# A change to a kernel

A Trainium2 kernel in raw Bass. Each change is traced through the code before it is run; then its result is given, and at the end why.

## The inputs

The reference program's inputs, by name, type and shape:

~~~text
x: float32 [2, 512, 128]
ctx_1024: float32 [2, 32, 128]
mask_BxS2_bf1: bool [2, 32]
g_xattn: float32 [1]
g_ffn: float32 [1]
L0_xattn_ln_x_g: float32 [128]
L0_xattn_ln_x_b: float32 [128]
L0_xattn_ln_l_g: float32 [128]
L0_xattn_ln_l_b: float32 [128]
L0_xattn_qn_g: float32 [64]
L0_xattn_kn_g: float32 [64]
L0_xattn_Wq: float32 [128, 1024]
L0_xattn_Wkv: float32 [128, 2048]
L0_xattn_Wout: float32 [1024, 128]
L0_xattn_bout: float32 [128]
L0_ffn_kernel_router_DE: float32 [128, 8]
L0_ffn_kernel_gating_EDF: float32 [8, 128, 256]
L0_ffn_kernel_up_EDF: float32 [8, 128, 256]
L0_ffn_kernel_down_EFD: float32 [8, 256, 128]
~~~

## The kernel

This version passes the check below. Parts that the changes do not touch are left out, as marked.

~~~python
from contextlib import ExitStack
import concourse.bass as bass
from concourse import mybir
P = 128
F32 = mybir.dt.float32
F32R = mybir.dt.float32r
F16 = mybir.dt.float16
BF16 = mybir.dt.bfloat16
U8 = mybir.dt.uint8
ALU = mybir.AluOpType
ACT = mybir.ActivationFunctionType
AX_X = mybir.AxisListType.X
LN_EPS = 1e-5
RMS_EPS = 1e-8
V_SCALE = 32.0
MASKED = 1e30
def flamingo_gated_block(nc, x, ctx_in, mask, g_xattn, g_ffn, ln_x_g, ln_x_b, ln_l_g, ln_l_b, qn_g, kn_g,
                         Wq, Wkv, Wout, bout, router, w_gate, w_up, w_down, out):
    B, N, D = x.shape
    C = ctx_in.shape[1]
    DH = qn_g.shape[0]
    INNER = Wq.shape[1]
    H = INNER // DH
    HG = 4
    NG = H // HG
    GC = HG * DH
    QT = N // P
    T = B * QT
    KEYS = N + C
    UNIT = QT * HG
    UNITS = B * NG
    ITEMS = UNITS * UNIT
    PER = B * UNIT
    KSTEPS = HG + 1
    TILES = QT + 1
    E, _, F = w_gate.shape
    FC = F // P
    W3 = 3 * GC
    with ExitStack() as ctx:
        def sb(name, shape, dt):
            return ctx.enter_context(nc.sbuf_tensor(name, shape, dt))
        def ps(name, shape, dt):
            return ctx.enter_context(nc.psum_tensor(name, shape, dt))
        def sem(name):
            return ctx.enter_context(nc.semaphore(name))
# ... lines 46 to 83 left out
        LNW = B * N + (B - 1) * C + P
        lnT_hi = sb("lnT_hi", [P, LNW], F32R)
        lnT_lo = sb("lnT_lo", [P, LNW], F32R)
        squares = [sb(f"squares{k}", [P, 512], F32) for k in range(2)]
        sumsq = sb("sumsq", [P, 2, 8], F32)
        meansq = sb("meansq", [P, 2, 8], F32)
        rms_l = sb("rms_l", [P, 2, 8], F32)
        rms_e = sb("rms_e", [P, 2, 8], F32)
# ... lines 92 to 101 left out
        NM, SUMS, RAW, SPLIT = 4, 4, 4, 4
# ... lines 103 to 136 left out
        z_ok, zT_ok, lnT_ok, lnhi_ok, lnlo_ok = sem("z_ok"), sem("zT_ok"), sem("lnT_ok"), sem("lnhi_ok"), sem("lnlo_ok")
        qk_mm, sq_ok, ss_ok, ms_ok, rl_ok, re_ok = (sem(n) for n in
                                                   ("qk_mm", "sq_ok", "ss_ok", "ms_ok", "rl_ok", "re_ok"))
        rms_step, norm_ok, gain_ok, qkhi_ok, qklo_ok = (sem(n) for n in
                                                        ("rms_step", "norm_ok", "gain_ok", "qkhi_ok", "qklo_ok"))
        qkT_ok, qkst_ok, v_mm, vhi_ok, vlo_ok = (sem(n) for n in ("qkT_ok", "qkst_ok", "v_mm", "vhi_ok", "vlo_ok"))
        ksw_ok, vbd_ok = sem("ksw_ok"), sem("vbd_ok")
        s_ok, max_ok, exp_ok, pT_ok, raw_ok, phi_ok, plo_ok, pv_ok = (sem(n) for n in (
            "s_ok", "max_ok", "exp_ok", "pT_ok", "raw_ok", "phi_ok", "plo_ok", "pv_ok"))
        pack_ok, den_ok, o_ok = sem("pack_ok"), sem("den_ok"), sem("o_ok")
        oT_mm, oTa_ok, oTv_ok, y_mm, x1t_ok, x1_ok = (sem(n) for n in
                                                      ("oT_mm", "oTa_ok", "oTv_ok", "y_mm", "x1t_ok", "x1_ok"))
        gates_in = sem("gates_in")
        gate_ok, wr_ok = sem("gate_ok"), sem("wr_ok")
        z2_ok, z2T_ok, x2T_ok, x2hi_ok, x2lo_ok, logit_ok = (sem(n) for n in (
            "z2_ok", "z2T_ok", "x2T_ok", "x2hi_ok", "x2lo_ok", "logit_ok"))
        rt_step, rt_exp_in, rt_exp, w_ok = sem("rt_step"), sem("rt_exp_in"), sem("rt_exp"), sem("w_ok")
        wsp_hi, wsp_lo, g_mm, u_mm, th_ok, gt_ok, hid_ok, d_mm, y_ok = (sem(n) for n in (
            "wsp_hi", "wsp_lo", "g_mm", "u_mm", "th_ok", "gt_ok", "hid_ok", "d_mm", "y_ok"))
        out_ok = sem("out_ok")
        def need(eng, s, i, per, c):
            if isinstance(i, int):
                if per * i + c > 0:
                    eng.wait_ge(s, per * i + c)
            else:
                eng.wait_ge(s, i * per + max(c, 1))
        FIRST = 9
        QK_SLOT = [-7, -4, -1, 2, 5]
        V_SLOT = [2, 5, 8, 11, 14]
        T_SLOT = [s + 7 for s in QK_SLOT]
        FIRST_QK = [s - UNIT + 3 for s in range(TILES)]
        first_shift = {id(QK_SLOT): FIRST_QK, id(T_SLOT): [s + 5 for s in FIRST_QK],
                       id(V_SLOT): [s + 7 for s in FIRST_QK]}
        WEIGHTS = [-6, -5, -4]
        BATCH1 = -8
        def is_first(i, u):
            return isinstance(i, int) and B * i + u == 0
        def qk_bank(i, u, t):
            return (scores[1][:, 512:1024], scores[0][:, 0:512], scores[0][:, 512:1024], scores[1][:, 0:512],
                    proj_qk[:, :])[t] if is_first(i, u) else proj_qk[:, :]
        def turn_bank(i, u, t):
            return ((attn_o, turned)[t % 2] if is_first(i, u) else proj_v)[:, :].bitcast(F16)
        def is_item(i, n):
            return not isinstance(i, int) or 0 <= PER * i + n < ITEMS
        def units_at(i, n):
            for u, s in ((n // UNIT + 1, n % UNIT), (n // UNIT + 2, n % UNIT - UNIT)):
                if s >= QK_SLOT[0] and (not isinstance(i, int) or 0 <= B * i + u < UNITS):
                    yield u, s
        def tiles_at(i, n, slots, lag):
            for u, s in units_at(i, n):
                for t, at in enumerate(slots):
                    if is_first(i, u):
                        at = first_shift[id(slots)][t] + UNIT
                    if at + lag == s:
                        yield u, t, TILES * u + t
        def run_slots(eng, slot):
            for n in range(FIRST_QK[0], FIRST):
                slot(0, n)
            with eng.Fori(0, NG - 1) as i:
                for n in range(FIRST, FIRST + PER):
                    slot(i, n)
            for n in range(FIRST, PER + 8):
                slot(NG - 1, n)
        def rows_cols(t):
            return (C, GC) if t == 0 else (P, 0)
        def steps_of(i, n):
            k = KSTEPS * (n // HG) + n % HG
            if n % HG == 0 and is_item(i, n - 1):
                yield k - 1, True
            if is_item(i, n):
                yield k, False
        KP = KSTEPS * PER // HG
        TP = TILES * B
        GP = PER // HG
        CH_B0A, CH_CTX, CH_B0B, CH_B1A, CH_B1B, CH_2A, CH_2B = range(7)
        CHAIN_ROWS = [P, B * C, P, P, P, P, P]
        CHAIN_COLS = [QT, 1, QT, QT, QT, QT, QT]
        XPER = 2 * B * FC
        XFIRST = 6
        XSLOTS = E * B * FC
        def is_slot(i, n):
            return not isinstance(i, int) or 0 <= XPER * i + n < XSLOTS
        def run_expert_slots(eng, slot):
            for n in range(-2, XFIRST):
                slot(0, n)
            with eng.Fori(0, E // 2 - 1) as i:
                for n in range(XFIRST, XFIRST + XPER):
                    slot(i, n)
            for n in range(XFIRST, XPER + 4):
                slot(E // 2 - 1, n)
        def expert_of(n):
            return n // 4, (n % 4) // FC, n % FC
        block = ctx.enter_context(nc.Block())
        @block.sync
        def _(sp):
            x_v = x.rearrange("b (t p) d -> p (b t) d", p=P)
            sp.dma_start(x_sb[:, 0:QT, :], x_v[:, 0:QT, :]).then_inc(x_in, 16)
            wq_v = Wq.rearrange("d (g c) -> d g c", g=NG)
            wkv_v = Wkv.rearrange("d (k g c) -> d k g c", k=2, g=NG)
            w_v = wqkv[:, :].rearrange("p (g k c) -> p g k c", g=NG, k=3)
            for k, g in enumerate((ln_l_g, ln_l_b, ln_x_g, ln_x_b)):
                sp.dma_start(gains[:, k:k + 1], g.unsqueeze(1)).then_inc(gains_in, 16)
            sp.dma_start(w_v[:, 0, 0, :], wq_v[:, 0, :]).then_inc(w0_in, 16)
            sp.dma_start(w_v[:, 0, 1:3, :], wkv_v[:, :, 0, :]).then_inc(w0_in, 16)
            sp.dma_start(x_sb[:, QT:T, :], x_v[:, QT:T, :]).then_inc(x_in2, 16)
            sp.dma_start(head_gains[:, 0, :], qn_g.partition_broadcast(P)).then_inc(gains_in, 16)
            sp.dma_start(head_gains[:, 1, :], kn_g.partition_broadcast(P)).then_inc(gains_in, 16)
            sp.dma_start(mask_u8[:, :], mask.rearrange("b c -> (b c)").unsqueeze(0)).then_inc(gains_in, 16)
            sp.dma_start(w_v[:, 1:NG, 0, :], wq_v[:, 1:NG, :]).then_inc(w_in, 16)
            sp.dma_start(w_v[:, 1:NG, 1, :], wkv_v[:, 0, 1:NG, :]).then_inc(w_in, 16)
            sp.dma_start(w_v[:, 1:NG, 2, :], wkv_v[:, 1, 1:NG, :]).then_inc(w_in, 16)
            sp.dma_start(bout_b[:, :], bout.partition_broadcast(P)).then_inc(rest_in, 16)
            sp.dma_start(wr[:, :], router).then_inc(rest_in, 16)
            sp.dma_start(wout[:, :, :], Wout.rearrange("(c p) d -> p c d", p=P)).then_inc(rest_in, 16)
            sp.dma_start(wg[:, :].rearrange("p (e f) -> p e f", e=E), w_gate.rearrange("e d f -> d e f")).then_inc(moe_in, 16)
            sp.dma_start(wu[:, :].rearrange("p (e f) -> p e f", e=E), w_up.rearrange("e d f -> d e f")).then_inc(moe_in, 16)
            sp.dma_start(wd[:, :].rearrange("p (e c d) -> p e c d", e=E, c=FC),
                         w_down.rearrange("e (c p) d -> p e c d", p=P)).then_inc(moe_in, 16)
            def slot(i, n):
                for u, t, tau in tiles_at(i, n, V_SLOT, 1):
                    if t == 0:
                        if isinstance(i, int):
                            need(sp, vlo_ok, i, TP, tau + 1)
                        else:
                            need(sp, o_ok, i, GP, QT * (u - 1))
                        for h in range(HG):
                            sp.dma_start(
                                v_bd[u % B][C * h:C * (h + 1), :, DH * h:DH * (h + 1)],
                                v_ctx[u % B][:, h, :, :]).then_inc(vbd_ok, 16)
                for u, t, tau in tiles_at(i, n, T_SLOT, 1):
                    if t == TILES - 1:
                        need(sp, qkst_ok, i, TP, tau + 1)
                        sp.dma_start(k_sw[u % B][0:DH, :, :], k_st[u % B][DH:P, :, :]).then_inc(ksw_ok, 16)
                        sp.dma_start(k_sw[u % B][DH:P, :, :], k_st[u % B][0:DH, :, :]).then_inc(ksw_ok, 16)
            sp.wait_ge(const_ok, 1)
            run_slots(sp, slot)
            out_v = out.rearrange("b (t p) d -> p (b t) d", p=P)
            for half in range(B):
                sp.wait_ge(y_ok, (E - 1) * B * QT + (half + 1) * QT)
                sp.dma_start(out_v[:, half * QT:(half + 1) * QT, :], x1[:, half * QT:(half + 1) * QT, :]).then_inc(out_ok, 16)
            sp.wait_ge(out_ok, 16 * B)
        @block.gpsimd
        def _(pool):
            nc.gpsimd.memset(ident[:, :], 0.0).then_inc(const_z, 1)
            nc.gpsimd.memset(ones_row[:, :], 1.0)
            for e in range(E):
                nc.gpsimd.memset(falling[:, e:e + 1], float(E - e))
            pool.wait_ge(const_z, 1)
            nc.gpsimd.affine_select(out=ident[:, :], in_=ident[:, :], compare_op=ALU.not_equal, fill=1.0, base=0,
                                    pattern=[[-1, P]], channel_multiplier=1).then_inc(ident_h_ok, 1)
            for part in (lnT_hi, lnT_lo):
                nc.gpsimd.memset(part[:, B * (N + C):LNW].bitcast(F32), 0.0)
            for k in range(2):
                nc.gpsimd.memset(qk_hl[k][:, :, :, :], 0.0)
            for k in range(B):
                last = nc.gpsimd.memset(v_bd[k][:, :, :], 0.0)
            last.then_inc(const_ok, 1)
            def weights_lo(g):
                pool.wait_ge(whi_ok, g + 1)
                cols = slice(g * W3, (g + 1) * W3)
                nc.gpsimd.tensor_tensor(wqkv_lo[:, cols], wqkv[:, cols], wqkv_hi[:, cols].bitcast(F32),
                                        ALU.subtract).then_inc(wlo_ok, 1)
            weights_lo(0)
            pool.wait_ge(head_gain_ok, 1)
            def slot(i, n):
                if isinstance(i, int) and i == 0 and n - 5 in WEIGHTS:
                    weights_lo(1 + WEIGHTS.index(n - 5))
                for u, t, tau in tiles_at(i, n, QK_SLOT, 3):
                    if t:
                        need(pool, norm_ok, i, TP, tau + 1)
                        q = qk[tau % 2][:, 0:GC].rearrange("p (h d) -> p h d", d=DH)
                        nc.gpsimd.tensor_tensor(q, q, head_gain[:, :].unsqueeze(1).broadcast_to([P, HG, DH]),
                                                ALU.mult).then_inc(gain_ok, 1)
                for u, t, tau in [x for lag in (4, 5) for x in tiles_at(i, n, QK_SLOT, lag)
                                  if is_first(i, x[0]) == (lag == 4)]:
                    rows, c0 = rows_cols(t)
                    need(pool, qkhi_ok, i, TP, tau + 1)
                    hl = qk_hl[tau % 2]
                    nc.gpsimd.tensor_tensor(
                        hl[0:rows, c0 // DH:8, 1, :], qk[tau % 2][0:rows, c0:512].rearrange("p (h d) -> p h d", d=DH),
                        hl[0:rows, c0 // DH:8, 0, :], ALU.subtract).then_inc(qklo_ok, 1)
                for k, is_ctx in steps_of(i, n - 3):
                    w = P if is_ctx else 512
                    need(pool, phi_ok, i, KP, k + 1)
                    need(pool, pv_ok, i, KP, k + 1 - SPLIT)
                    nc.gpsimd.tensor_tensor(p_lo[k % SPLIT][:, 0:w], p_raw[k % RAW][:, 0:w], p_hi[k % SPLIT][:, 0:w],
                                            ALU.subtract).then_inc(plo_ok, 1)
            run_slots(pool, slot)
            def expert_slot(i, n):
                e, half, c = expert_of(n + 2)
                if (n + 2) % 4 == 0 and is_slot(i, n + 2):
                    need(pool, wsp_hi, i, 4, 2 * e + 2)
                    need(pool, u_mm, i, XPER, 4 * (e - 1))
                    for k, w in enumerate((wg, wu)):
                        nc.gpsimd.tensor_tensor(wgu_lo[e % 2][:, k * F:(k + 1) * F], w[:, bass.ds(i * (2 * F) + e * F, F)],
                                                wgu_hi[e % 2][:, k * F:(k + 1) * F].bitcast(F32),
                                                ALU.subtract).then_inc(wsp_lo, 1)
            run_expert_slots(pool, expert_slot)
        @block.scalar
        def _(act):
# ... lines 337 to 343 left out
            def rsqrt_start(c):
                r, n = CHAIN_ROWS[c], CHAIN_COLS[c]
                act.wait_ge(var_ok, c + 1)
                nc.scalar.activation(ln_l[0:r, c, 0:n], ln_v[0:r, c, 0:n], ACT.Ln).then_inc(lnl_ok, 1)
                act.wait_ge(lnl_ok, c + 1)
                nc.scalar.activation(ln_e[0:r, c, 0:n], ln_l[0:r, c, 0:n], ACT.Exp, scale=-0.5).then_inc(lne_ok, 1)
            def weights_hi(g):
                act.wait_ge(w0_in if g == 0 else w_in, 32 if g == 0 else 48)
                nc.scalar.copy(wqkv_hi[:, g * W3:(g + 1) * W3], wqkv[:, g * W3:(g + 1) * W3]).then_inc(whi_ok, 1)
# ... lines 353 to 358 left out
            def with_gain(k, bank, cols, g):
                act.wait_ge(zT_ok, k + 1)
                w = cols.stop - cols.start
                nc.scalar.activation(lnT[:, cols], bank[:, 0:w], ACT.Identity, scale=gains[:, g:g + 1],
                                     bias=gains[:, g + 1:g + 2]).then_inc(lnT_ok, 1)
# ... lines 364 to 366 left out
            def raw(i, k, w):
                need(act, pT_ok, i, KP, k + 1)
                need(act, plo_ok, i, KP, k + 1 - RAW)
                nc.scalar.copy(p_raw[k % RAW][:, 0:w], turned[:, 0:w]).then_inc(raw_ok, 1)
            def slot(i, n):
                if isinstance(i, int) and i == 0:
                    if n == BATCH1:
                        with_gain(2, turned, slice(N, B * N), 0)
                    if n in WEIGHTS:
                        weights_hi(1 + WEIGHTS.index(n))
                rms = list(tiles_at(i, n, QK_SLOT, 2))
                m = n - 1
                if is_item(i, m):
# ... lines 380 to 386 left out
                for u, t, tau in rms:
                    rows, c0 = rows_cols(t)
                    need(act, ms_ok, i, TP, tau + 1)
                    nc.scalar.activation(rms_l[0:rows, tau % 2, c0 // DH:8], meansq[0:rows, tau % 2, c0 // DH:8],
                                         ACT.Ln).then_inc(rl_ok, 1)
                for u, t, tau in rms:
                    rows, c0 = rows_cols(t)
                    need(act, rl_ok, i, TP, tau + 1)
                    nc.scalar.activation(rms_e[0:rows, tau % 2, c0 // DH:8], rms_l[0:rows, tau % 2, c0 // DH:8],
                                         ACT.Exp, scale=-0.5).then_inc(re_ok, 1)
                steps = list(steps_of(i, n - 2))
                if steps and steps[0][1]:
                    raw(i, steps[0][0], P)
                for u, t, tau in tiles_at(i, n, V_SLOT, 0):
                    rows, _ = rows_cols(t)
                    need(act, v_mm, i, TP, tau + 1)
                    if t == 0:
                        need(act, vbd_ok, i, 16 * HG * B, 16 * HG * (u - 1))
                        o = v_ctx[u % B][:, :, 0, :]
                        p = proj_v[0:C, 0:GC].rearrange("p (h d) -> p h d", d=DH)
# ... lines 407 to 410 left out
                    nc.scalar.activation(o, p, ACT.Copy, scale=V_SCALE).then_inc(vhi_ok, 1)
                for u, t, tau in tiles_at(i, n, QK_SLOT, 1):
                    rows, c0 = rows_cols(t)
                    need(act, qk_mm, i, TP, tau + 1)
                    need(act, ss_ok, i, TP, tau - 1)
                    nc.scalar.activation(squares[tau % 2][0:rows, c0:512], qk_bank(i, u, t)[0:rows, c0:512],
                                         ACT.Square).then_inc(sq_ok, 1)
                for u, t, tau in tiles_at(i, n, T_SLOT, 1):
                    need(act, qkT_ok, i, TP, tau + 1)
                    need(act, s_ok, i, PER, UNIT * (u - 1))
                    tr = turn_bank(i, u, t)
                    if t == 0:
                        nc.scalar.copy(k_st[u % B][:, :, N:KEYS],
                                       tr[:, 512:1024].rearrange("p (h c) -> p h c", c=P)[:, :, 0:C]).then_inc(qkst_ok, 1)
                    else:
                        cols = slice((t - 1) * P, t * P)
                        nc.scalar.copy(q_st[u % B][:, :, cols], tr[:, 0:512].rearrange("p (h c) -> p h c", c=P))
                        nc.scalar.copy(k_st[u % B][:, :, cols],
                                       tr[:, 512:1024].rearrange("p (h c) -> p h c", c=P)).then_inc(qkst_ok, 1)
                if steps and not steps[-1][1]:
                    raw(i, steps[-1][0], 512)
            run_slots(act, slot)
# ... lines 433 to 449 left out
            def expert_slot(i, n):
                e, half, c = expert_of(n + 2)
                if (n + 2) % 4 == 0 and is_slot(i, n + 2):
                    need(act, u_mm, i, XPER, 4 * (e - 1))
                    for k, w in enumerate((wg, wu)):
                        nc.scalar.copy(wgu_hi[e % 2][:, k * F:(k + 1) * F],
                                       w[:, bass.ds(i * (2 * F) + e * F, F)]).then_inc(wsp_hi, 1)
                if is_slot(i, n):
                    need(act, g_mm, i, XPER, n + 1)
                    need(act, gt_ok, i, XPER, n - 1)
                    nc.scalar.activation(th[n % 2][:, :], scores[n % 2][:, 0:512], ACT.Tanh, scale=0.5).then_inc(th_ok, 1)
            run_expert_slots(act, expert_slot)
        @block.vector
        def _(dve):
            def norm_stats(k, rows, src):
                nc.vector.bn_stats(stats[0:rows, k, :], src).then_inc(bn_ok, 1)
            def norm_moments(k, rows, done):
                dve.wait_ge(bn_ok, done)
                return nc.vector.bn_aggr(moments[0:rows, k, :], stats[0:rows, k, :])
            step = [0]
            def link(ins):
                step[0] += 1
                ins.then_inc(newton, 1)
                dve.wait_ge(newton, step[0])
            def rsqrt_finish(c):
                r, n = CHAIN_ROWS[c], CHAIN_COLS[c]
                v, e = ln_v[0:r, c, 0:n], ln_e[0:r, c, 0:n]
                a = [ln_t[0:r, c, k, 0:n] for k in range(3)]
                dve.wait_ge(lne_ok, c + 1)
                link(nc.vector.tensor_tensor(a[0], e, e, ALU.mult))
                link(nc.vector.tensor_tensor(a[1], a[0], v, ALU.mult))
                link(nc.vector.tensor_scalar(a[2], a[1], -0.5, 1.5, ALU.mult, ALU.add))
                link(nc.vector.tensor_tensor(ln_r[0:r, c, 0:n], a[2], e, ALU.mult))
            def first_norm(b, c):
                tiles = range(b * QT, (b + 1) * QT)
                dve.wait_ge(x_in if b == 0 else x_in2, 16)
                done = bn[0]
                for t in tiles:
                    norm_stats(t, P, x_sb[:, t, :])
                    bn[0] += 1
                for k, t in enumerate(tiles):
                    last = norm_moments(t, P, done + k + 1)
                link(last)
                nc.vector.tensor_scalar(ln_v[:, c, :], moments[:, b * QT:(b + 1) * QT, 1], LN_EPS, None,
                                        ALU.add).then_inc(var_ok, 1)
            def second_norm(b, c1, c2):
                var = moments[:, b * QT:(b + 1) * QT, 1]
                link(nc.vector.tensor_tensor(ln_t[:, c2, 0, :], ln_r[:, c1, :], ln_r[:, c1, :], ALU.mult))
                link(nc.vector.tensor_tensor(ln_t[:, c2, 1, :], ln_t[:, c2, 0, :], var, ALU.mult))
                nc.vector.tensor_scalar(ln_v[:, c2, :], ln_t[:, c2, 1, :], LN_EPS, None, ALU.add).then_inc(var_ok, 1)
            def normalise(b, c1, c2):
                link(nc.vector.tensor_tensor(ln_s[:, b * QT:(b + 1) * QT], ln_r[:, c1, :], ln_r[:, c2, :], ALU.mult))
                for t in range(b * QT, (b + 1) * QT):
                    nc.vector.tensor_scalar(z[:, t, :], x_sb[:, t, :], moments[:, t, 0:1], ln_s[:, t:t + 1],
                                            ALU.subtract, ALU.mult).then_inc(z_ok, 1)
            def split_ln(k, cols):
                dve.wait_ge(lnT_ok, k + 1)
                nc.vector.tensor_copy(lnT_hi[:, cols], lnT[:, cols]).then_inc(lnhi_ok, 1)
                dve.wait_ge(lnhi_ok, k + 1)
                nc.vector.tensor_tensor(lnT_lo[:, cols], lnT[:, cols], lnT_hi[:, cols].bitcast(F32),
                                        ALU.subtract).then_inc(lnlo_ok, 1)
# ... lines 511 to 516 left out
            nc.vector.tensor_scalar(ln_v[0:B * C, CH_CTX, 0:1], moments[0:B * C, T, 1:2], LN_EPS, None,
                                    ALU.add).then_inc(var_ok, 1)
            rsqrt_finish(CH_B0A)
            second_norm(0, CH_B0A, CH_B0B)
            rsqrt_finish(CH_CTX)
            nc.vector.tensor_scalar(z[0:B * C, T, :], ctx_sb[:, :], moments[0:B * C, T, 0:1], ln_r[0:B * C, CH_CTX, 0:1],
                                    ALU.subtract, ALU.mult).then_inc(z_ok, 1)
            first_norm(1, CH_B1A)
            rsqrt_finish(CH_B0B)
            normalise(0, CH_B0A, CH_B0B)
            rsqrt_finish(CH_B1A)
            second_norm(1, CH_B1A, CH_B1B)
            dve.wait_ge(ident_h_ok, 1)
            nc.vector.tensor_copy(ident_h[:, :], ident[:, :]).then_inc(ident_h_ok, 1)
            dve.wait_ge(gains_in, 16 * 7)
            nc.vector.scalar_tensor_tensor(out=head_gain[:, :], in0=head_gains[:, 0, :], scalar=DH ** -0.5,
                                           in1=head_gains[:, 1, :], op0=ALU.mult, op1=ALU.mult).then_inc(head_gain_ok, 1)
            nc.vector.tensor_scalar(mask_row[:, :], mask_u8[:, :], 1.0, MASKED, ALU.subtract, ALU.mult).then_inc(mask_ok, 1)
            dve.wait_ge(const_ok, 1)
            split_ln(0, slice(B * N, B * N + B * C))
            split_ln(1, slice(0, N))
            rsqrt_finish(CH_B1B)
            normalise(1, CH_B1A, CH_B1B)
            def newton_step(i, n, k):
                for u, t, tau in tiles_at(i, n, QK_SLOT, 2):
                    rows, c0 = rows_cols(t)
                    h0 = c0 // DH
                    e = rms_e[0:rows, tau % 2, h0:8]
                    a = [rms_t[0:rows, tau % 2, j, h0:8] for j in range(2)]
                    if k == 0:
                        need(dve, re_ok, i, TP, tau + 1)
                        nc.vector.tensor_tensor(a[0], e, meansq[0:rows, tau % 2, h0:8], ALU.mult).then_inc(rms_step, 1)
                    elif k == 1:
                        need(dve, rms_step, i, 3 * TP, 3 * tau + 1)
                        nc.vector.scalar_tensor_tensor(out=a[1], in0=a[0], scalar=-0.5, in1=e, op0=ALU.mult,
                                                       op1=ALU.mult).then_inc(rms_step, 1)
                    else:
                        need(dve, rms_step, i, 3 * TP, 3 * tau + 2)
                        nc.vector.scalar_tensor_tensor(out=rms_r[0:rows, tau % 2, h0:8], in0=a[1], scalar=1.5, in1=e,
                                                       op0=ALU.add, op1=ALU.mult).then_inc(rms_step, 1)
            def slot(i, n):
                if isinstance(i, int) and n == BATCH1:
                    split_ln(2, slice(N, B * N))
                if n % HG == 1 and is_item(i, n - 9):
                    g = (n - 9) // HG
                    need(dve, pv_ok, i, KP, KSTEPS * (g + 1))
                    need(dve, den_ok, i, 2 * GP, 2 * g + 2)
                    if g % QT == QT - 1 and (not isinstance(i, int) or B * i + g // QT + 2 < UNITS):
                        need(dve, vlo_ok, i, TP, TILES * (g // QT + 2) + 1)
                    u, qt = g // QT, g % QT
                    t = (u % B) * QT + qt
                    o = o_sb[:, bass.ds(i * GC + (t * INNER + (u // B) * GC), GC)].rearrange("p (h d) -> p h d", d=DH)
                    nc.vector.tensor_tensor(o, attn_o[:, 0:GC].rearrange("p (h d) -> p h d", d=DH),
                                            inv_sums[:, g % 2, :].unsqueeze(2).broadcast_to([P, HG, DH]),
                                            ALU.mult).then_inc(o_ok, 1)
                if is_item(i, n):
                    need(dve, s_ok, i, PER, n + 1)
                    need(dve, exp_ok, i, PER, n + 1 - NM)
                    nc.vector.tensor_reduce(neg_max[:, n % NM:n % NM + 1], scores[n % 2][:, 0:KEYS], AX_X, ALU.max,
                                            negate=True).then_inc(max_ok, 1)
                for k, is_ctx in steps_of(i, n - 3):
                    w = P if is_ctx else 512
                    need(dve, raw_ok, i, KP, k + 1)
                    need(dve, pv_ok, i, KP, k + 1 - SPLIT)
                    nc.vector.tensor_copy(p_hi[k % SPLIT][:, 0:w], p_raw[k % RAW][:, 0:w]).then_inc(phi_ok, 1)
                newton_step(i, n, 0)
                if n % HG == 1 and is_item(i, n - 2):
                    g = (n - 2) // HG
                    need(dve, exp_ok, i, PER, n - 1)
                    need(dve, pT_ok, i, KP, KSTEPS * (g - 1))
                    nc.vector.tensor_copy(probs_c[g % 2][:, :].rearrange("p (h c) -> p h c", c=C),
                                          probs[g % 2][:, :, N:KEYS]).then_inc(pack_ok, 1)
                if n % HG == 2 and is_item(i, n - 3):
                    g = (n - 3) // HG
                    need(dve, exp_ok, i, PER, n - 2)
                    nc.vector.tensor_scalar(sums_s[:, g % 2, :], sums[:, g % SUMS, :], V_SCALE, None,
                                            ALU.mult).then_inc(den_ok, 1)
                newton_step(i, n, 1)
                for u, t, tau in tiles_at(i, n, V_SLOT, 0):
                    need(dve, vhi_ok, i, TP, tau + 1)
                    if t == 0:
                        hi, lo = v_ctx[u % B][:, :, 0, :], v_ctx[u % B][:, :, 1, :]
                        p = proj_v[0:C, 0:GC].rearrange("p (h d) -> p h d", d=DH)
                    else:
                        hi, lo = v_hl[u % B][:, 0, t - 1, :], v_hl[u % B][:, 1, t - 1, :]
                        p = proj_v[:, 0:GC]
                    nc.vector.scalar_tensor_tensor(out=lo, in0=p, scalar=V_SCALE, in1=hi, op0=ALU.mult,
                                                   op1=ALU.subtract).then_inc(vlo_ok, 1)
                newton_step(i, n, 2)
                if n % HG == 2 and is_item(i, n - 3):
                    g = (n - 3) // HG
                    need(dve, den_ok, i, 2 * GP, 2 * g + 1)
                    need(dve, o_ok, i, GP, g - 1)
                    nc.vector.reciprocal(inv_sums[:, g % 2, :], sums_s[:, g % 2, :]).then_inc(den_ok, 1)
                for u, t, tau in tiles_at(i, n, QK_SLOT, 2):
                    rows, c0 = rows_cols(t)
                    need(dve, rms_step, i, 3 * TP, 3 * tau + 3)
                    need(dve, qklo_ok, i, TP, tau - 1)
                    nc.vector.tensor_tensor(qk[tau % 2][0:rows, c0:512].rearrange("p (h d) -> p h d", d=DH),
                                            qk_bank(i, u, t)[0:rows, c0:512].rearrange("p (h d) -> p h d", d=DH),
                                            rms_r[0:rows, tau % 2, c0 // DH:8].unsqueeze(2).broadcast_to(
                                                [rows, 8 - c0 // DH, DH]), ALU.mult).then_inc(norm_ok, 1)
                for u, t, tau in tiles_at(i, n, QK_SLOT, 3):
                    rows, c0 = rows_cols(t)
                    if t:
                        need(dve, gain_ok, i, B * QT, QT * u + t)
                    else:
                        need(dve, norm_ok, i, TP, tau + 1)
                    need(dve, qkT_ok, i, TP, tau - 1)
                    nc.vector.tensor_copy(qk_hl[tau % 2][0:rows, c0 // DH:8, 0, :],
                                          qk[tau % 2][0:rows, c0:512].rearrange("p (h d) -> p h d", d=DH)).then_inc(qkhi_ok, 1)
                for u, t, tau in tiles_at(i, n, QK_SLOT, 1):
                    rows, c0 = rows_cols(t)
                    h0 = c0 // DH
                    need(dve, sq_ok, i, TP, tau + 1)
                    need(dve, norm_ok, i, TP, tau - 1)
                    nc.vector.tensor_reduce(sumsq[0:rows, tau % 2, h0:8],
                                            squares[tau % 2][0:rows, c0:512].rearrange("p (h d) -> p h d", d=DH),
                                            AX_X, ALU.add).then_inc(ss_ok, 1)
                    need(dve, ss_ok, i, TP, tau + 1)
                    nc.vector.tensor_scalar(meansq[0:rows, tau % 2, h0:8], sumsq[0:rows, tau % 2, h0:8], 1.0 / DH,
                                            RMS_EPS ** 2, ALU.mult, ALU.max).then_inc(ms_ok, 1)
            run_slots(dve, slot)
            def oT_half(t):
                dve.wait_ge(oT_mm, t + 1)
                if t >= 2:
                    dve.wait_ge(y_mm, t - 1)
                nc.vector.tensor_copy(oT[t % 2][:, 512:1024], scores[t % 2][:, 512:1024]).then_inc(oTv_ok, 1)
            dve.wait_ge(rest_in, 16 * 3)
            nc.vector.tensor_copy(wr_hl[:, 0, :], wr[:, :]).then_inc(wr_ok, 1)
            dve.wait_ge(wr_ok, 1)
            nc.vector.tensor_tensor(wr_hl[:, 1, :], wr[:, :], wr_hl[:, 0, :].bitcast(F32), ALU.subtract).then_inc(wr_ok, 1)
            dve.wait_ge(gate_ok, 1)
            oT_half(0)
            for t in range(T):
                if t + 1 < T:
                    oT_half(t + 1)
                dve.wait_ge(y_mm, t + 1)
                y = (proj_qk, proj_v)[t % 2][:, 0:D]
                link(nc.vector.tensor_tensor(x1_t[:, t % 2, :], y, bout_b[:, :], ALU.add))
                nc.vector.scalar_tensor_tensor(out=x1[:, t, :], in0=x1_t[:, t % 2, :], scalar=gates_t[:, 0:1],
                                               in1=x_sb[:, t, :], op0=ALU.mult, op1=ALU.add).then_inc(x1_ok, 1)
                dve.wait_ge(x1_ok, t + 1)
                norm_stats(t, P, x1[:, t, :])
                bn[0] += 1
                link(norm_moments(t, P, bn[0]))
                if t % QT == QT - 1:
                    b = t // QT
                    nc.vector.tensor_scalar(ln_v[:, CH_2A + b, :], moments[:, b * QT:(b + 1) * QT, 1], LN_EPS, None,
                                            ALU.add).then_inc(var_ok, 1)
            for b in range(B):
                rsqrt_finish(CH_2A + b)
# ... lines 669 to 677 left out
            def over(v):
                return v.unsqueeze(2).broadcast_to([P, T, E])
            fall = falling[:, :].unsqueeze(1).broadcast_to([P, T, E])
            rstep = [0]
            def rlink(ins):
                rstep[0] += 1
                ins.then_inc(rt_step, 1)
                dve.wait_ge(rt_step, rstep[0])
            dve.wait_ge(logit_ok, T)
            lg = turned[:, 0:T * 2 * E].rearrange("p (t k e) -> p t k e", t=T, k=2)
            rlink(nc.vector.tensor_copy(rt[:, 2, :, :], lg[:, :, 0, :]))
            rlink(nc.vector.tensor_tensor(rt[:, 3, :, :], rt[:, 2, :, :], lg[:, :, 1, :], ALU.add))
            rlink(nc.vector.tensor_reduce(rs[:, 0, :], rt[:, 3, :, :], AX_X, ALU.max))
            nc.vector.tensor_tensor(rt[:, 0, :, :], rt[:, 3, :, :], over(rs[:, 0, :]), ALU.subtract).then_inc(rt_exp_in, 1)
            dve.wait_ge(rt_exp, 1)
            rlink(nc.vector.tensor_reduce(rs[:, 1, :], rt[:, 1, :, :], AX_X, ALU.add))
            rlink(nc.vector.reciprocal(rs[:, 2, :], rs[:, 1, :]))
            rlink(nc.vector.tensor_tensor(rt[:, 4, :, :], rt[:, 1, :, :], over(rs[:, 2, :]), ALU.mult))
# ... lines 696 to 698 left out
            for k in range(2):
                a = [rt[:, 5 + 4 * k + j, :, :] for j in range(4)]
                pos = rs[:, 7, :] if k else rs[:, 0, :]
                rlink(nc.vector.tensor_reduce(best[k], prob, AX_X, ALU.max))
                rlink(nc.vector.tensor_tensor(a[0], prob, over(best[k]), ALU.is_ge))
                rlink(nc.vector.tensor_tensor(a[1], a[0], fall, ALU.mult))
                rlink(nc.vector.tensor_reduce(pos, a[1], AX_X, ALU.max))
                rlink(nc.vector.tensor_tensor(a[2], a[1], over(pos), ALU.is_equal))
                hot.append(a[2])
                if k == 0:
                    rlink(nc.vector.scalar_tensor_tensor(out=a[3], in0=a[2], scalar=-2.0, in1=prob, op0=ALU.mult,
                                                         op1=ALU.add))
                    prob = a[3]
            nc.vector.tensor_tensor(rs[:, 4, :], best[1], best[0], ALU.subtract).then_inc(rt_exp_in, 1)
            dve.wait_ge(rt_exp, 2)
            rlink(nc.vector.tensor_scalar(rs[:, 0, :], rs[:, 5, :], 1.0, None, ALU.add))
            rlink(nc.vector.reciprocal(rs[:, 1, :], rs[:, 0, :]))
            dve.wait_ge(gate_ok, 1)
# ... lines 717 to 719 left out
            rlink(nc.vector.tensor_tensor(rt[:, 14, :, :], hot[1], over(rs[:, 7, :]), ALU.mult))
            nc.vector.tensor_tensor(w_tok[:, :, :], rt[:, 13, :, :], rt[:, 14, :, :], ALU.add).then_inc(w_ok, 1)
            dve.wait_ge(w_ok, 1)
            def expert_slot(i, n):
                if is_slot(i, n):
                    need(dve, th_ok, i, XPER, n + 1)
                    need(dve, hid_ok, i, XPER, n - 1)
                    nc.vector.scalar_tensor_tensor(out=gt[n % 2][:, :], in0=th[n % 2][:, :], scalar=1.0,
                                                   in1=scores[n % 2][:, 0:512], op0=ALU.add,
                                                   op1=ALU.mult).then_inc(gt_ok, 1)
                    need(dve, gt_ok, i, XPER, n + 1)
# ... lines 731 to 734 left out
                m = n - 2
                if is_slot(i, m) and m % FC == FC - 1:
                    e, half, _ = expert_of(m)
                    need(dve, d_mm, i, XPER, m + 1)
                    for k in range(QT):
                        t = half * QT + k
                        need(dve, y_ok, i, 2 * T, T * (e - 1) + t + 1)
                        nc.vector.scalar_tensor_tensor(
                            out=x1[:, t, :], in0=(turned, attn_o)[half][:, k * D:(k + 1) * D],
                            scalar=w_tok[:, t, bass.ds(i * 2 + e, 1)], in1=x1[:, t, :], op0=ALU.mult,
                            op1=ALU.add).then_inc(y_ok, 1)
            run_expert_slots(dve, expert_slot)
        @block.tensor
        def _(pe):
# ... lines 749 to 751 left out
            def turn_rows(b, bank):
                for t in range(QT):
                    pe.wait_ge(z_ok, 1 + b * QT + t + 1)
                    last = nc.tensor.transpose(bank[:, t * P:(t + 1) * P], z[:, b * QT + t, :], ident[:, :])
                last.then_inc(zT_ok, 1)
            turn_rows(0, proj_qk)
            pe.wait_ge(ident_h_ok, 2)
            pe.wait_ge(mask_ok, 1)
            def project(i, u, t, out_ap, c0, cols):
                first = B * N + (u % B) * C if t == 0 else (u % B) * N + (t - 1) * P
                toks = slice(first, first + P)
                w = bass.ds(i * W3 + ((u // B) * W3 + c0), cols)
                nc.tensor.matmul(out_ap, lnT_hi[:, toks], wqkv_hi[:, w], start=True, stop=False)
                nc.tensor.matmul(out_ap, lnT_hi[:, toks], wqkv_lo[:, w], start=False, stop=False)
                return nc.tensor.matmul(out_ap, lnT_lo[:, toks], wqkv_hi[:, w], start=False, stop=True)
            def proj_v_free(i, u, s):
                jobs = sorted([(a, 0, t) for t, a in enumerate(V_SLOT)] + [(a, 1, t) for t, a in enumerate(T_SLOT)])
                k = jobs.index(s)
                v, (_, kind, t) = (u, jobs[k - 1]) if k else (u - 1, jobs[-1])
                need(pe, (vlo_ok, qkst_ok)[kind], i, TP, TILES * v + t + 1)
            def times_values(i, k, cols, o, vh, vl, wait, start, stop):
                hi, lo = p_hi[k % SPLIT], p_lo[k % SPLIT]
                if wait:
                    need(pe, phi_ok, i, KP, k + 1)
                nc.tensor.matmul(o, hi[:, cols], vh, start=start, stop=False, skip_group_check=True)
                nc.tensor.matmul(o, hi[:, cols], vl, start=False, stop=False, skip_group_check=True)
                if wait:
                    need(pe, plo_ok, i, KP, k + 1)
                return nc.tensor.matmul(o, lo[:, cols], vh, start=False, stop=stop, skip_group_check=True)
            def slot(i, n):
                if isinstance(i, int) and n == BATCH1:
                    pe.wait_ge(lnT_ok, 1)
                    turn_rows(1, turned)
                if (n - 5) % HG == 0 and is_item(i, n - 6):
                    u = (n - 6) // UNIT
                    if (n - 6) % UNIT == HG - 1:
                        need(pe, vbd_ok, i, 16 * HG * B, 16 * HG * (u + 1))
                    times_values(i, KSTEPS * ((n - 5) // HG) - 1, slice(0, P), attn_o[:, 0:GC], v_bd[u % B][:, 0, :],
                                 v_bd[u % B][:, 1, :], True, False, True).then_inc(pv_ok, 1)
                if is_item(i, n):
                    u, qt, h = n // UNIT, (n % UNIT) // HG, n % HG
                    b = u % B
                    if n % UNIT == 0:
                        need(pe, qkst_ok, i, TP, TILES * (u + 1))
                        need(pe, ksw_ok, i, 32 * B, 32 * (u + 1))
                    need(pe, exp_ok, i, PER, n - 1)
# ... lines 798 to 803 left out
                    nc.tensor.matmul(s[:, N:KEYS], ones_row[:, :], mask_row[:, b * C:(b + 1) * C], start=False,
                                     stop=True).then_inc(s_ok, 1)
                for u, t, tau in tiles_at(i, n, V_SLOT, 0):
                    if not is_first(i, u):
                        proj_v_free(i, u, (V_SLOT[t], 0, t))
                    elif t:
                        need(pe, vlo_ok, i, TP, tau)
                    project(i, u, t, proj_v[:, 0:GC], 2 * GC, GC).then_inc(v_mm, 1)
                if (n - 2) % HG == 0 and is_item(i, n - 3):
                    g = (n - 3) // HG
                    need(pe, pack_ok, i, GP, g + 1)
                    need(pe, raw_ok, i, KP, KSTEPS * g + HG)
                    nc.tensor.transpose(turned[:, 0:P], probs_c[g % 2][:, :], ident[:, :]).then_inc(pT_ok, 1)
                if is_item(i, n - 2):
# ... lines 818 to 824 left out
                    last.then_inc(pT_ok, 1)
                for u, t, tau in tiles_at(i, n, QK_SLOT, 0):
                    need(pe, wlo_ok, i, 1, u // B + 1)
                    if isinstance(i, int) and i == 0 and u < B:
                        pe.wait_ge(lnlo_ok, (2 if u == 0 else 3) if t else 1)
                        if u == 0 and t == TILES - 1:
                            pe.wait_ge(lnT_ok, 2)
                    if not is_first(i, u):
                        need(pe, norm_ok, i, TP, tau)
                    _, c0 = rows_cols(t)
                    project(i, u, t, qk_bank(i, u, t)[:, c0:512], c0, 2 * GC - c0).then_inc(qk_mm, 1)
                for u, t, tau in tiles_at(i, n, T_SLOT, 0):
                    if not is_first(i, u):
                        proj_v_free(i, u, (T_SLOT[t], 1, t))
                    elif t == 1:
                        pe.wait_ge(lnT_ok, 3)
                    elif t > 1:
                        need(pe, qkst_ok, i, TP, tau - 1)
                    need(pe, qklo_ok, i, TP, tau + 1)
                    _, c0 = rows_cols(t)
                    tr = turn_bank(i, u, t)
                    for j in range(c0 // DH, 8):
                        last = nc.tensor.transpose(tr[:, j * P:(j + 1) * P], qk_hl[tau % 2][:, j, :, :], ident_h[:, :])
                    last.then_inc(qkT_ok, 1)
                if is_item(i, n - 5):
                    m = n - 5
                    u, h = m // UNIT, m % HG
                    if m % UNIT == 0:
                        need(pe, vlo_ok, i, TP, TILES * (u + 1))
                    if h == 0:
                        need(pe, o_ok, i, GP, m // HG)
                    k = KSTEPS * (m // HG) + h
                    for c in range(QT):
                        vh, vl = (v_hl[u % B][:, part, c, h * DH:(h + 1) * DH] for part in range(2))
                        last = times_values(i, k, slice(c * P, (c + 1) * P), attn_o[:, h * DH:(h + 1) * DH], vh, vl,
                                            c == 0, h == 0 and c == 0, False)
                    last.then_inc(pv_ok, 1)
            run_slots(pe, slot)
            def turn(t):
                if t < 2:
                    pe.wait_ge(o_ok, NG * T)
                else:
                    pe.wait_ge(oTa_ok, t - 1)
                    pe.wait_ge(oTv_ok, t - 1)
                for c in range(H // 2):
                    last = nc.tensor.transpose(scores[t % 2][:, c * P:(c + 1) * P],
                                               o_sb[:, t * INNER + c * P:t * INNER + (c + 1) * P], ident[:, :])
                last.then_inc(oT_mm, 1)
# ... lines 873 to 901 left out
            def expert_slot(i, n):
                if is_slot(i, n):
                    e, half, c = expert_of(n)
                    toks = slice(half * N, (half + 1) * N)
                    if n % 4 == 0:
                        need(pe, wsp_lo, i, 4, 2 * e + 2)
                    if isinstance(i, int) and i == 0 and n < 4:
                        pe.wait_ge(x2lo_ok, B)
                    need(pe, hid_ok, i, XPER, n - 1)
# ... lines 911 to 918 left out
                if is_slot(i, m):
                    e, half, c = expert_of(m)
                    need(pe, hid_ok, i, XPER, m + 1)
                    if c == 0:
                        need(pe, y_ok, i, 2 * T, T * (e - 1) + (half + 1) * QT)
                        if isinstance(i, int) and i == 0 and m < 4:
                            pe.wait_ge(w_ok, 1)
                    for k in range(QT):
# ... lines 927 to 932 left out
_INS = ['x', 'ctx_1024', 'mask_BxS2_bf1', 'g_xattn', 'g_ffn', 'L0_xattn_ln_x_g', 'L0_xattn_ln_x_b', 'L0_xattn_ln_l_g',
# ... lines 934 to 936 left out
_OUTS = [((2, 512, 128), 'float32')]
def kernel(**inputs):
# ... lines 939 to 944 left out
    for name in _INS:
        a = _np.ascontiguousarray(inputs[name])
        arrays[f"in_{name}_dram"] = a
        args.append(nc.dram_tensor(f"in_{name}_dram", a.shape, _mybir.dt.from_np(a.dtype), kind="ExternalInput").ap())
    for k, (shape, dtype) in enumerate(_OUTS):
        dt = _mybir.dt.from_np(_np.dtype(dtype))
        args.append(nc.dram_tensor(f"out_{k}_dram", shape, dt, kind="ExternalOutput").ap())
# ... lines 952 to 956 left out
~~~

## The check

Each version is built for the chip and then run in the instruction-level simulator with its race detector on. The run must end, and the outputs must be finite and agree with the reference within bounds. A version can fail by a data race, a semaphore race, a deadlock, NaN or inf, wrong values, a read of memory that it has not written, or a refusal by the build. The simulator fills memory that was never written with NaN and refuses most reads of bytes that still belong to an earlier tile. The race detector takes semaphore waits and drains, with what follows from them, as order. Queue order serves between TensorE's matmuls and transposes, except in the row-tile case below; on another engine it does not order a compute instruction's write after an earlier compute instruction's read, whatever the distance. It also counts as data races, when nothing orders them, two engines on one PSUM bank and 32-partition quadrant, reads included; two matmuls from different row tiles of one tiling mode into one bank and quadrant; and two Pool instructions in which different Q7 cores both read or both write the same 16 partitions, the cores being counted from each operand's start partition. A wait on an engine's compute instruction covers its earlier compute instructions. Most reads of SBUF or PSUM bytes last written under another tensor's name are refused, padding included.

## Change 1, to the kernel above

~~~diff
--- before.py
+++ after.py
@@ -164,11 +164,11 @@
         QK_SLOT = [-7, -4, -1, 2, 5]
         V_SLOT = [2, 5, 8, 11, 14]
         T_SLOT = [s + 7 for s in QK_SLOT]
-        FIRST_QK = [s - UNIT + 3 for s in range(TILES)]
+        FIRST_QK = [s - UNIT - 1 for s in range(TILES)]
         first_shift = {id(QK_SLOT): FIRST_QK, id(T_SLOT): [s + 5 for s in FIRST_QK],
-                       id(V_SLOT): [s + 7 for s in FIRST_QK]}
-        WEIGHTS = [-6, -5, -4]
-        BATCH1 = -8
+                       id(V_SLOT): [s + 5 for s in FIRST_QK]}
+        WEIGHTS = [-6, -4, -2]
+        BATCH1 = -12
         def is_first(i, u):
             return isinstance(i, int) and B * i + u == 0
         def qk_bank(i, u, t):
@@ -256,6 +256,7 @@
                 for u, t, tau in tiles_at(i, n, V_SLOT, 1):
                     if t == 0:
                         if isinstance(i, int):
+                            need(sp, vbd_ok, i, 16 * HG * B, 16 * HG * u)
                             need(sp, vlo_ok, i, TP, tau + 1)
                         else:
                             need(sp, o_ok, i, GP, QT * (u - 1))
@@ -299,8 +300,8 @@
             weights_lo(0)
             pool.wait_ge(head_gain_ok, 1)
             def slot(i, n):
-                if isinstance(i, int) and i == 0 and n - 5 in WEIGHTS:
-                    weights_lo(1 + WEIGHTS.index(n - 5))
+                if isinstance(i, int) and i == 0 and n - 8 in WEIGHTS:
+                    weights_lo(1 + WEIGHTS.index(n - 8))
                 for u, t, tau in tiles_at(i, n, QK_SLOT, 3):
                     if t:
                         need(pool, norm_ok, i, TP, tau + 1)
@@ -537,6 +538,18 @@
             split_ln(1, slice(0, N))
             rsqrt_finish(CH_B1B)
             normalise(1, CH_B1A, CH_B1B)
+            def mean_squares(i, n):
+                for u, t, tau in tiles_at(i, n, QK_SLOT, 1):
+                    rows, c0 = rows_cols(t)
+                    h0 = c0 // DH
+                    need(dve, sq_ok, i, TP, tau + 1)
+                    need(dve, norm_ok, i, TP, tau - 1)
+                    nc.vector.tensor_reduce(sumsq[0:rows, tau % 2, h0:8],
+                                            squares[tau % 2][0:rows, c0:512].rearrange("p (h d) -> p h d", d=DH),
+                                            AX_X, ALU.add).then_inc(ss_ok, 1)
+                    need(dve, ss_ok, i, TP, tau + 1)
+                    nc.vector.tensor_scalar(meansq[0:rows, tau % 2, h0:8], sumsq[0:rows, tau % 2, h0:8], 1.0 / DH,
+                                            RMS_EPS ** 2, ALU.mult, ALU.max).then_inc(ms_ok, 1)
             def newton_step(i, n, k):
                 for u, t, tau in tiles_at(i, n, QK_SLOT, 2):
                     rows, c0 = rows_cols(t)
@@ -579,6 +592,9 @@
                     need(dve, raw_ok, i, KP, k + 1)
                     need(dve, pv_ok, i, KP, k + 1 - SPLIT)
                     nc.vector.tensor_copy(p_hi[k % SPLIT][:, 0:w], p_raw[k % RAW][:, 0:w]).then_inc(phi_ok, 1)
+                early = isinstance(i, int) and i == 0 and n <= FIRST_QK[-1] + 1
+                if early:
+                    mean_squares(i, n)
                 newton_step(i, n, 0)
                 if n % HG == 1 and is_item(i, n - 2):
                     g = (n - 2) // HG
@@ -625,17 +641,8 @@
                     need(dve, qkT_ok, i, TP, tau - 1)
                     nc.vector.tensor_copy(qk_hl[tau % 2][0:rows, c0 // DH:8, 0, :],
                                           qk[tau % 2][0:rows, c0:512].rearrange("p (h d) -> p h d", d=DH)).then_inc(qkhi_ok, 1)
-                for u, t, tau in tiles_at(i, n, QK_SLOT, 1):
-                    rows, c0 = rows_cols(t)
-                    h0 = c0 // DH
-                    need(dve, sq_ok, i, TP, tau + 1)
-                    need(dve, norm_ok, i, TP, tau - 1)
-                    nc.vector.tensor_reduce(sumsq[0:rows, tau % 2, h0:8],
-                                            squares[tau % 2][0:rows, c0:512].rearrange("p (h d) -> p h d", d=DH),
-                                            AX_X, ALU.add).then_inc(ss_ok, 1)
-                    need(dve, ss_ok, i, TP, tau + 1)
-                    nc.vector.tensor_scalar(meansq[0:rows, tau % 2, h0:8], sumsq[0:rows, tau % 2, h0:8], 1.0 / DH,
-                                            RMS_EPS ** 2, ALU.mult, ALU.max).then_inc(ms_ok, 1)
+                if not early:
+                    mean_squares(i, n)
             run_slots(dve, slot)
             def oT_half(t):
                 dve.wait_ge(oT_mm, t + 1)
~~~

### Trace

1. Hunks in order.
 - Schedule constants: `FIRST_QK` moves from -13..-9 to -17..-13. The first unit's turn slots become -12..-8 (were -8..-4) and its value slots -12..-8 (were -6..-2). `WEIGHTS` becomes [-6, -4, -2] and `BATCH1` -12.
 - SP: a wait on `vbd_ok` before the `v_bd` copies in the static slots.
 - Pool: `weights_lo` offset 5 becomes 8.
 - DVE: the mean-square block becomes `mean_squares`, touching `squares`, `sumsq`, `meansq`, `ss_ok`, `ms_ok`.
 - DVE: it is called before `newton_step(i, n, 0)` when `early`, else at its old place.

2. Numbers. `WEIGHTS` has three entries beside group 0, so NG=4. `x` gives B=2, N=512, QT=4, and 512 columns over 8 heads give DH=64. So UNIT=16, PER=32, TILES=5. `steps_of` and `probs_c` make HG*C=128, so C=32.

3. Does the slot generator still reach the first unit? At n=-17, `n // UNIT` is -2: u=-1 is refused and u=0 has s=15-16=-1, which passes `s >= QK_SLOT[0]`. `at` is -17+16=-1, a match. For unit 0, s=n+16 holds through n=-1 with s=15. The last use, T lag 1 of tile 4, is at n=-7, s=9. `run_slots` starts at `FIRST_QK[0]`, so nothing is dropped. Unit 1 begins at n=-7 (s=-7), as before.

4. Early means, n from -16 to -12 (tile t at n=-16+t). Could DVE wait for something behind itself? It waits `sq_ok` t+1, from ACT in the same slot. Before that square, ACT does Ln and Exp of tile t-1, needing `ms_ok` t, given by DVE one slot earlier. The square also needs `ss_ok` t-1, older still. DVE's `norm_ok` t-1 means tiles up to t-2, whose norm is at slot n-1. At n=-12, t=4: ACT first does `with_gain(2)` and the value copy of tile 0, needing PE's `zT_ok` 3 and `v_mm` 1 from slot -12; neither needs DVE's slot -12. The wait is satisfiable.

5. Buffer reuse under the earlier means. `meansq[t % 2]` was read for tile t-2 by ACT's Ln and by newton step 0. DVE's `norm_ok` t-1 wait follows `rms_step` and `re_ok` of t-2, which cover both. `sumsq` was read by the preceding tile's same-parity `tensor_scalar`, covered by the same wait. `squares` is guarded by `ss_ok` t-1. `rms_e` of t is written only after `ms_ok` t+1, which follows norm t-2, hence newton step 2 of t-2. `rms_r` is read by norm t-2, also finished. Moving the block ahead of norm t-1 removes no needed wait, since t-1 uses the other parity. The RAW inside, reduce to scalar op, keeps `need(dve, ss_ok, i, TP, tau + 1)`.

6. Does each mean run exactly once? The limit is `FIRST_QK[-1] + 1` = -12, exactly tile 4's lag-1 slot. Unit 1's first mean is at -6, the late place. `early` is false in the Fori because `i` is not an int.

7. `BATCH1` at -12. PE waits `lnT_ok` 1 and `z_ok` up to 9; `normalise(1, ...)` stands before DVE's slots, so these arrive. PE turns into `turned`, ACT reads it, DVE splits after `lnT_ok` 3. Could T tile 1 overwrite `turned` at -11 too soon? `elif t == 1: pe.wait_ge(lnT_ok, 3)` closes that. Tile 0 goes to `attn_o`, another bank. The context transpose is in left-out lines 749-751, but T tile 0 already comes after `lnT_ok` 1 on PE. The split writes columns 512..1023, while unit 0 reads 0..511 and 1024 up.

8. V and T in the same slots: do they share a bank? For the first unit `turn_bank` is `attn_o` or `turned`, V is `proj_v`, and QK of unit 0 ended at -13. V tile t waits `vlo_ok` t, from DVE one slot before. T tile t waits `qkst_ok` t-1 for t>1, from ACT's slot -13+t, and `qklo_ok` t+1.

9. The tight chain: QK at -17+t, norm at -15+t, gain and high part at -14+t, low part at -13+t, T at -12+t. DVE's high part of t waits `qkT_ok` t-1, that is T of t-2 at PE slot -14+t, the same slot number.
 - Slot -12: high part of tile 2 waits T 0. PE reaches it after BATCH1 and V 0, neither needing DVE's slot -12; `qklo_ok` 1 is from Pool's -13.
 - Slot -11: high part of 3 waits T 1. Before it on PE is V 1, needing `vlo_ok` 1 from DVE's -12. Norm 4 waits `qklo_ok` 3: Pool -11 does gain 3 (norm 3, DVE -12) and then low 2 (high 2, DVE -12).
 - Slot -10: high part of 4 waits T 2, which needs `qkst_ok` 1 from ACT -11 and `qklo_ok` 3 from Pool -11.
 - Slots -9 and -8 have only V, T and the last low part at -9, from high 4 at -10. No cycle appears.

10. Handing banks to later work. Unit 1's QK at -7 uses `proj_qk` and waits `norm_ok` 5 (DVE -11). Its first job on `proj_v` is T 0 at n=0; `proj_v_free` takes the preceding unit's last job, V tile 4, so `vlo_ok` 5. Unit 0's turns never used `proj_v`, so that suffices. `attn_o` is next written at n=5; is ACT's T 4 read at -7 covered, as V 4 now ends at -8, earlier than that read? PE's item 0 waits `qkst_ok` 5 at n=0, which covers it. `turned` at n=2 and the score banks come after the same wait, whose chain includes the norms.

11. SP. For u=0 the added threshold is 0 and no wait is emitted. For u=1 at n=3 it is 16*4*1=64, the four copies issued at slot -11 after `vlo_ok` 1. They need nothing later, and SP's ksw wait at -7 (`qkst_ok` 5) comes from ACT -7. PE's 64 at n=9 can then no longer be met by unit 1's counts. No V tile 0 falls in the static tail, so i=3 never meets this line. `v_bd` slot 0 has its zero memset behind SP's `const_ok` wait.

12. Weights. ACT writes groups 1..3 at -6, -4, -2 after `w_in` 48. Pool subtracts at n=2, 4, 6, all below FIRST=9, waiting `whi_ok` 2, 3, 4. Group 1 is first used by unit 2 at n=9 with `wlo_ok` 2, so order survives the later slots. Pool's ordinary jobs are merely delayed.

13. Operands, shapes and names are otherwise those of the moved block; no allocation grows. Left-out lines (partly left out: expert_slot, kernel, slot) hold the exp and score bodies, which the diff does not alter. The riskiest new access is T tile 1 into `turned` so close after batch 1's turn; `pe.wait_ge(lnT_ok, 3)` closes it. The early `meansq` write is closed by `need(dve, norm_ok, i, TP, tau - 1)`. No fault was found; the forecast is a pass.

Verdict before the run: it passes the check (chance of passing: 88 in 100).

### Result

The version passed the check.

## Why change 1 passed

A near version failed with a semaphore race:

~~~text
SemaphoreRace: PE (I-6791) waits for semaphore $143 vbd_ok >= 64, which can be met by SP (I-77) (incremented it to 16), SP (I-78) (incremented it to 32), SP (I-79) (incremented it to 48), SP (I-80) (incremented it to 64) and also by SP (I-82) (incremented it to 80), SP (I-83) (incremented it to 96), SP (I-84) (incremented it to 112), SP (I-85) (incremented it to 128): on hardware the wait may pass after either.
~~~

From that version to this one:

~~~diff
--- before.py
+++ after.py
@@ -167,5 +167,5 @@
         FIRST_QK = [s - UNIT - 1 for s in range(TILES)]
         first_shift = {id(QK_SLOT): FIRST_QK, id(T_SLOT): [s + 5 for s in FIRST_QK],
-                       id(V_SLOT): [s + 10 for s in FIRST_QK]}
+                       id(V_SLOT): [s + 5 for s in FIRST_QK]}
         WEIGHTS = [-6, -4, -2]
         BATCH1 = -12
@@ -257,4 +257,5 @@
                     if t == 0:
                         if isinstance(i, int):
+                            need(sp, vbd_ok, i, 16 * HG * B, 16 * HG * u)
                             need(sp, vlo_ok, i, TP, tau + 1)
                         else:
~~~

The easiest place to break is the shared count `vbd_ok`. Unit 0's four copies take it to 64, unit 1's four to 128, and PE's first wait on it, at n=9 in the loop's first trip, asks for 64. If unit 1's copies are issued before unit 0's are known to be complete, 64 can be reached by a mixture.

In the near version the V shift `s + 10` put unit 0's copies at SP slot -6, after the `ksw_ok` copies at -7, and nothing waited on them before slot 3. The message names that pair: I-77 to I-80 (16 to 64) against I-82 to I-85 (80 to 128).

Here `need(sp, vbd_ok, i, 16 * HG * B, 16 * HG * u)` makes SP wait for 64 before unit 1's copies. The rule, from the message, is that different increments must not be able to meet one wait; the Trainium skill's DMA page gives the same hazard for DMAs sharing a semaphore.

The V shift `s + 5` also returns the copies to slot -11, before the `ksw_ok` pair, as in the starting kernel (-5 before -3). In the near version PE's `ksw_ok` wait does not order their increments: its pair is issued before them. The new wait does order them. Either hunk alone: not run.

On a chip. No chip run of this version is shown, and a pass in the simulator leaves that open.

The trace in hindsight. The forecast was right. Step 11 decided it: SP waits for 64 at n=3, so "PE's 64 at n=9 can then no longer be met by unit 1's counts". Recounted: QK of tile t at -17+t, norm at -15+t, low part at -13+t, turn at -12+t; `norm_ok` 5 and `vlo_ok` 5 guard `proj_qk` and `proj_v` for unit 1, and `qkst_ok` 5 at n=0 guards `attn_o`, `turned` and the score banks for the attention items; Pool's weight slots are 2, 4 and 6. The pass settles the checker's view of the tight chain in step 9 and of `turned` in step 7. Step 13 named T tile 1 as riskiest, while the near run broke at `vbd_ok`. Step 7's remark on the context transpose and step 13's on the exp and score bodies rest on left-out lines.

To carry over. When a schedule shift moves DMAs that count on a shared semaphore, check that the next batch is issued only once the batch before is known to be complete: a wait for its full count by its issuer gives that, and a wait for a DMA issued ahead of that batch does not.
